# A change to a kernel

A Trainium2 kernel in raw Bass. Each change is traced through the code before it is run; then its result is given, and at the end why.

## The kernel

This version passes the check below. Parts that the changes do not touch are left out, as marked.

~~~python
import math
from contextlib import ExitStack
import numpy as np
import concourse.bass as bass
from concourse import mybir
F32 = mybir.dt.float32
BF16 = mybir.dt.bfloat16
U32 = mybir.dt.uint32
ALU = mybir.AluOpType
ACT = mybir.ActivationFunctionType
AX = mybir.AxisListType
B, S, D = 16, 512, 256
P = 128
T = S // P
KD = D // P
H, HD = 16, 16
PAIRS = H // 2
HALF = PAIRS // 2
M, W, R, CR = 16, 8, 8, 8
DFF = 4 * D
KF = DFF // P
I = 704
IH = I // 2
KI = -(-I // P)
IP = KI * P
BLK = 16
ALPHA, MIX, STEP_A = 3.0, 0.15, 6.0
QSCALE = MIX / math.sqrt(CR)
ROW = S + P
GROUPS = [(0, 0), (0, 1), (0, 2), (1, 0), (1, 1), (2, 0)]
NG = len(GROUPS)
HROWS = CR * NG
BROWS = 6
KROWS = 2 * (HROWS + BROWS)
SHIFT = 2
SROWS = KROWS + 2 * SHIFT
PAST = [S - P * (j + 1) for j in range(T - 1)]
PAST0 = [S + sum(PAST[:j]) for j in range(T - 1)]
PW = S + sum(PAST)
UNITS = [[0], [1, 2]]
MAXUNITS = [[(0, 3)], [(0, 2), (0, 0)], [(1, 3)], [(1, 2), (1, 0)], [(0, 1), (1, 1)]]
ROUND = 1.5 * 2.0 ** 23
FP4ROUND = 1.5 * 2.0 ** 22
TIES_DOWN = 1.0 - 2.0 ** -22
TWO_PI = float(np.nextafter(np.float32(2 * np.pi), np.float32(0)))
EPS = 1e-5
class Event:
    def __init__(self, sem, per, by=1):
        self.sem, self.per, self.by = sem, per, by
    def wait(self, eng, b, k=None):
        if isinstance(b, int) and b < 0:
            return
        k = self.per - 1 if k is None else k
        eng.wait_ge(self.sem, b * (self.per * self.by) + (k + 1) * self.by)
ORDER = dict(
    head=dict(
# ... lines 57 to 71 left out
        vector="""
# ... lines 73 to 75 left out
            pre:fr.11 pre:st.8 pre:fr.12 pre:fr.13 pre:cp.7 pre:wr.0 pre:st.9 pre:ws.1 pre:cp.8 pre:cp.9 pro:v.0
            pro:v.1 pre:st.10 pre:st.11 pre:fr.14 pre:cp.10 pro:mx.0.0.0 pro:mx.0.0.1 pro:mx.0.0.2 pro:mx.0.0.3
            pro:mx.0.0.4 pro:mx.0.1.0 pro:mx.0.1.1 pro:mx.0.1.2 pro:mx.0.1.3 pro:mx.0.1.4 pro:mx.0.2.0 pro:mx.0.2.1
            pro:mx.0.2.2 pro:mx.0.2.3 pro:mx.0.2.4 pro:mx.0.3.0 pro:mx.0.3.1 pre:cp.11 pre:st.12 pre:st.13 pre:st.14
            pre:cp.12 pre:st.15 pre:cp.13 pro:mx.0.3.2 pro:mx.0.3.3 pro:mx.0.3.4 pre:cp.14 pre:cp.15 pro:mfin.0 pre:mr
            pre:wr.1 pre:pooled pre:fr.15 pre:poolT first:mx.1.0.0 pre:modT pre:peak first:mx.1.0.1 pre:topk pro:xr
            pre:kw pre:ws.2 first:mx.1.0.2 first:mx.1.0.3 first:norm pro:xr2 pre:wr.2 first:mx.1.0.4 first:mx.1.1.0
            first:mx.1.1.1 first:mx.1.1.2 pre:soft first:proj.0 first:xq first:proj.1 first:xr first:v.0 first:proj.2
            first:xr2 first:mx.1.1.3 first:mx.1.1.4 first:muld.0.0 first:mx.1.2.0 first:mx.1.2.1 first:mx.1.2.2
            first:muld.0.1 first:mx.1.2.3 first:muld.1.0 first:muld.1.1 first:mx.1.2.4 first:mx.1.3.0 first:mx.1.3.1
            first:mx.1.3.2 first:mx.1.3.3 first:mx.1.3.4 first:mfin.1 first:muld.2.0 first:silu.0.0 first:muld.2.1
            first:silu.0.1 first:muld.3.0 pre:pad first:hq.0 first:muld.3.1 first:v.1 first:hr.0 first:silu.1.0
            first:silu.1.1 first:muld.4.0 first:hq.1 first:muld.4.1 first:silu.2.0 first:mx.0.0.0 first:silu.2.1
            first:muld.5.0 first:mx.0.0.1 first:mx.0.0.2 first:hq.2 first:mx.0.0.3 first:muld.5.1 first:hr.1
            first:mx.0.0.4 first:mx.0.1.0 first:dn.0 first:ctxt.0 first:muld.6.0 first:silu.3.0 first:mx.0.1.1
            first:mx.0.1.2 first:silu.3.1 first:hr.2 first:muld.6.1 first:mx.0.1.3 first:mx.0.1.4 first:mx.0.2.0
            first:muld.7.0 first:mx.0.2.1 first:ctxt.1 first:muld.7.1 first:mx.0.2.2 first:mx.0.2.3 first:mx.0.2.4
            first:mx.0.3.0 first:hq.3 first:mx.0.3.1 pre:join first:hr.3 first:mx.0.3.2 first:mx.0.3.3 first:ctxt.2
            first:dn.1 first:mx.0.3.4 first:mfin.0 first:dn.2 first:ctxt.3 first:dn.3
        """,
        tensor="""
            pre:arg.0 pre:sum.0 pre:sum.1 pre:arg.1 pre:arg.2 pre:arg.3 pre:arg.4 pre:arg.5 pre:sum.2 pre:sum.3
            pre:sum.4 pro:xT.0 pro:xT.1 pre:arg.6 pre:arg.7 pre:arg.8 pre:arg.9 pro:proj.0 pro:proj.1 pro:proj.2
            pre:sum.5 pre:arg.10 pre:arg.11 pre:sum.6 pre:arg.12 pre:arg.13 pre:sum.7 pre:sum.8 pre:arg.14 pro:v.0
            pro:v.1 pro:mx.0.0.0 pro:mx.0.0.1 pro:mx.0.0.2 pro:mx.0.0.3 pro:mx.0.0.4 pro:mx.0.1.0 pre:sum.9
            pro:mx.0.1.1 pro:mx.0.1.2 pro:mx.0.1.3 pro:mx.0.1.4 pre:sum.10 pro:mx.0.2.0 pro:mx.0.2.1 pro:mx.0.2.2
            pro:mx.0.2.3 pro:mx.0.2.4 pre:sum.11 pro:mx.0.3.0 pro:mx.0.3.1 pre:arg.15 pre:sum.12 pro:mx.0.3.2
            pre:sum.13 pro:mx.0.3.3 pro:mx.0.3.4 pre:sum.14 pre:sum.15 pro:mT.0 pre:sum.16 pre:sum.17 first:mx.1.0.0
            pre:poolT first:mx.1.0.1 pre:mod pre:gl pre:wide first:mx.1.0.2 first:mx.1.0.3 pre:kern first:mx.1.0.4
            first:mx.1.1.0 first:mx.1.1.1 first:mx.1.1.2 pre:wt.0 pre:wt.1 pre:join first:xT.0 first:xT.1 pre:wt.2
            pre:wt.3 pre:wt.4 pre:wt.5 pre:wt.6 pre:wt.7 pre:wt.8 first:proj.0 first:proj.1 first:v.0 pro:xqT
            first:proj.2 first:gu.0.0 first:mx.1.1.3 first:mx.1.1.4 first:gu.0.1 first:sc.0.0 first:mx.1.2.0
            first:sc.0.1 first:mx.1.2.1 first:mx.1.2.2 first:sc.0.2 first:sc.0.3 first:sc.0.4 first:mx.1.2.3
            first:sc.0.5 first:sc.1.0 first:sc.1.1 first:sc.1.2 first:sc.1.3 first:mx.1.2.4 first:mx.1.3.0
            first:sc.1.4 first:sc.1.5 first:sc.2.0 first:mx.1.3.1 first:mx.1.3.2 first:sc.2.1 first:mx.1.3.3
            first:mx.1.3.4 first:v.1 first:mT.1 first:sc.2.2 first:sc.2.3 first:sc.2.4 first:sc.2.5 first:sc.3.0
            first:sc.3.1 first:pv.0 first:sc.3.2 first:sc.3.3 first:gu.1.0 first:sc.3.4 first:sc.3.5 first:gu.1.1
            first:sc.4.0 first:sc.4.1 first:gu.2.0 first:sc.4.2 first:sc.4.3 first:gu.2.1 first:mx.0.0.0
            first:mx.0.0.1 first:sc.4.4 first:sc.4.5 first:tr.0.0 first:tr.0.1 first:sc.5.0 first:sc.5.1
            first:mx.0.0.2 first:pv.1 first:sc.5.2 first:sc.5.3 first:mx.0.0.3 first:mx.0.0.4 first:dn.0 first:sc.5.4
            first:ctxt.0 first:sc.5.5 first:sc.6.0 first:mx.0.1.0 first:gu.3.0 first:mx.0.1.1 first:gu.3.1
            first:mx.0.1.2 first:sc.6.1 first:xqT first:sc.6.2 first:ctxt.1 first:mx.0.1.3 first:mx.0.1.4 first:sc.6.3
            first:sc.6.4 first:pv.2 first:sc.6.5 first:mx.0.2.0 first:sc.7.0 first:sc.7.1 first:tr.1.0 first:mx.0.2.1
            first:sc.7.2 first:sc.7.3 first:mx.0.2.2 first:tr.1.1 first:mx.0.2.3 first:sc.7.4 first:sc.7.5
            first:tr.2.0 first:tr.2.1 first:mx.0.2.4 first:mx.0.3.0 first:dn.1 first:mx.0.3.1 first:pv.3
            first:mx.0.3.2 first:ctxt.2 first:mx.0.3.3 first:dn.2 first:mx.0.3.4 first:tr.3.0 first:tr.3.1
            first:ctxt.3 first:mT.0 first:dn.3
        """,
        scalar="""
            pre:rnd.0 pre:rnd.1 pre:rnd.2 pre:rnd.3 pre:rnd.4 pre:rnd.5 pro:xT.0 pre:sin.0 pre:sin.1 pre:sin.2
            pro:xT.1 pre:sin.3 pre:rnd.6 pro:proj.0 pre:rnd.7 pre:sin.4 pre:rnd.8 pre:sin.5 pre:rnd.9 pre:rnd.10
            pro:proj.1 pre:rnd.11 pre:rnd.12 pro:proj.2 pro:projm.0 pre:sin.6 pre:sin.7 pro:projm.1 pro:projm.2
            pre:rnd.13 pre:rnd.14 pre:rnd.15 pro:mT.0 pre:sin.8 pre:sin.9 pre:sin.10 pre:sin.11 pre:peak pre:sin.12
            pre:sin.13 pre:sin.14 pre:sin.15 pre:tanh pre:wt.0 pre:wt.1 pre:wt.2 pre:wt.3 pre:wt.4 first:xT.0
            first:xT.1 pre:wt.5 pre:wt.6 pre:wt.7 pre:wt.8 first:proj.0 pre:dexp first:proj.1 pro:xqT first:vcopy
            first:proj.2 first:silu.0.0 first:projm.0 first:sc.0.0 first:projm.1 first:sc.0.1 first:projm.2
            first:sc.0.2 first:sc.0.3 first:sc.0.4 first:sc.0.5 first:sc.1.0 first:sc.1.1 first:sc.1.2 first:sc.1.3
            first:sc.1.4 first:sc.1.5 first:silu.0.1 first:sc.2.0 first:sc.2.1 first:sc.2.2 first:sc.2.3 first:sc.2.4
            first:sc.2.5 first:mT.1 first:sc.3.0 first:sc.3.1 first:ctxe.0 first:sc.3.2 first:sc.3.3 first:sc.3.4
            first:silu.1.0 first:sc.3.5 first:silu.1.1 first:sc.4.0 first:sc.4.1 first:sc.4.2 first:sc.4.3
            first:silu.2.0 first:silu.2.1 first:sc.4.4 first:sc.4.5 first:sc.5.0 first:sc.5.1 first:tr.0.0
            first:tr.0.1 first:sc.5.2 first:sc.5.3 pre:join first:sc.5.4 first:sc.5.5 first:sc.6.0 first:ctxe.1
            first:dn.0 first:silu.3.0 first:silu.3.1 first:sc.6.1 first:sc.6.2 first:sc.6.3 first:sc.6.4 first:xqT
            first:sc.6.5 first:sc.7.0 first:sc.7.1 first:tr.1.0 first:sc.7.2 first:sc.7.3 first:sc.7.4 first:tr.1.1
            first:ctxe.2 first:sc.7.5 first:tr.2.0 first:tr.2.1 first:ctxe.3 first:dn.1 first:dn.2 first:tr.3.0
            first:tr.3.1 first:mT.0 first:dn.3
        """,
    ),
    mid=dict(
        sync="""
            T.0 load.1 T.1 T.2 xload T.3 mio.1 T.4 splitio T.5 load.0 T.6 T.7 fin mio.0
        """,
        gpsimd="""
            ln1 mul.0 lnb1 xnb mul.1 hq.0 mul.2 hr.0 projm.0 mul.3 hq.1 projm.1 hr.1 projm.2 xq xr mul.4 hq.2 mul.5
            ln2 hr.2 fin mul.6 hq.3 mul.7 hr.3
        """,
        vector="""
            out.0 out.1 ln1 muld.0.0 silu.0.0 lnc1 silu.0.1 muld.0.1 mx.1.0.0 lnb1 mx.1.0.1 mx.1.0.2 muld.1.0 mx.1.0.3
            silu.1.0 mx.1.0.4 mx.1.1.0 muld.1.1 mx.1.1.1 mx.1.1.2 mx.1.1.3 mx.1.1.4 muld.2.0 mx.1.2.0 mx.1.2.1 hq.0
            mx.1.2.2 mx.1.2.3 norm mx.1.2.4 mx.1.3.0 muld.2.1 mx.1.3.1 mx.1.3.2 mx.1.3.3 mx.1.3.4 muld.3.0 mfin.1 hr.0
            silu.1.1 f2.0 muld.3.1 proj.0 hq.1 f2.1 ctxt.0 proj.1 proj.2 muld.4.0 hr.1 xq muld.4.1 xr xr2 silu.2.0
            muld.5.0 silu.2.1 hq.2 v.0 v.1 muld.5.1 f2.2 hr.2 mx.0.0.0 mx.0.0.1 f2.3 ln2 mx.0.0.2 mx.0.0.3 muld.6.0
            silu.3.0 ctxt.1 muld.6.1 lnc2 lnb2 mx.0.0.4 mx.0.1.0 dn.0 silu.3.1 muld.7.0 mx.0.1.1 mx.0.1.2 mx.0.1.3
            mx.0.1.4 hq.3 muld.7.1 mx.0.2.0 mx.0.2.1 mx.0.2.2 mx.0.2.3 mx.0.2.4 dn.1 ctxt.2 hr.3 mx.0.3.0 mx.0.3.1
            dn.2 mx.0.3.2 mx.0.3.3 mx.0.3.4 mfin.0 ctxt.3 dn.3
        """,
        tensor="""
            cT out.0 out.1 sc.0.0 gu.0.0 sc.0.1 gu.0.1 sc.0.2 sc.0.3 mx.1.0.0 mx.1.0.1 sc.0.4 gu.1.0 sc.0.5 mx.1.0.2
            sc.1.0 hT sc.1.1 mx.1.0.3 sc.1.2 sc.1.3 mx.1.0.4 mx.1.1.0 sc.1.4 f1.0.0 mx.1.1.1 mx.1.1.2 f1.0.1 sc.1.5
            sc.2.0 mx.1.1.3 mx.1.1.4 f1.0.2 mx.1.2.0 mx.1.2.1 f1.0.3 mx.1.2.2 mx.1.2.3 sc.2.1 sc.2.2 pv.0 sc.2.3
            mx.1.2.4 mx.1.3.0 gu.1.1 mx.1.3.1 sc.2.4 xT.0 sc.2.5 sc.3.0 mx.1.3.2 xT.1 sc.3.1 ctxt.0 mx.1.3.3 mx.1.3.4
            f2.0 mT.1 sc.3.2 sc.3.3 proj.0 sc.3.4 proj.1 proj.2 sc.3.5 f2.1 sc.4.0 sc.4.1 f1.1.0 tr.0.0 f1.1.1 f1.1.2
            f1.1.3 sc.4.2 sc.4.3 gu.2.0 gu.2.1 sc.4.4 sc.4.5 v.0 sc.5.0 sc.5.1 v.1 f2.2 tr.0.1 sc.5.2 sc.5.3 f2.3
            sc.5.4 sc.5.5 mx.0.0.0 mx.0.0.1 pv.1 sc.6.0 mx.0.0.2 mx.0.0.3 gu.3.0 sc.6.1 ctxt.1 sc.6.2 sc.6.3 mx.0.0.4
            mx.0.1.0 sc.6.4 dn.0 sc.6.5 sc.7.0 gu.3.1 mx.0.1.1 pv.2 mx.0.1.2 sc.7.1 tr.1.0 mx.0.1.3 tr.1.1 mx.0.1.4
            tr.2.0 sc.7.2 sc.7.3 mx.0.2.0 dn.1 sc.7.4 mx.0.2.1 sc.7.5 tr.2.1 mx.0.2.2 ctxt.2 mx.0.2.3 mx.0.2.4 dn.2
            mx.0.3.0 mx.0.3.1 pv.3 mx.0.3.2 mx.0.3.3 xqT mx.0.3.4 tr.3.0 tr.3.1 ctxt.3 mT.0 dn.3
        """,
        scalar="""
            cT sc.0.0 vcopy silu.0.0 sc.0.1 silu.0.1 sc.0.2 sc.0.3 sc.0.4 sc.0.5 sc.1.0 hT silu.1.0 sc.1.1 sc.1.2
            sc.1.3 sc.1.4 sc.1.5 sc.2.0 f1.0.0 f1.0.1 f1.0.2 f1.0.3 sc.2.1 sc.2.2 sc.2.3 ctxe.0 sc.2.4 xT.0 sc.2.5
            silu.1.1 xT.1 sc.3.0 sc.3.1 mT.1 sc.3.2 sc.3.3 proj.0 projm.0 sc.3.4 proj.1 sc.3.5 proj.2 sc.4.0 sc.4.1
            projm.1 projm.2 tr.0.0 f1.1.0 f1.1.1 f1.1.2 f1.1.3 sc.4.2 sc.4.3 sc.4.4 sc.4.5 silu.2.0 gscopy sc.5.0
            sc.5.1 silu.2.1 sc.5.2 sc.5.3 sc.5.4 sc.5.5 tr.0.1 sc.6.0 ctxe.1 silu.3.0 sc.6.1 sc.6.2 sc.6.3 sc.6.4
            sc.6.5 sc.7.0 dn.0 silu.3.1 ctxe.2 sc.7.1 tr.1.0 tr.1.1 sc.7.2 sc.7.3 sc.7.4 sc.7.5 tr.2.0 dn.1 tr.2.1
            dn.2 ctxe.3 xqT tr.3.0 tr.3.1 mT.0 dn.3
        """,
    ),
# ... lines 184 to 241 left out
PARTS = dict(head=dict(pre=-2, pro=-1, first=0), mid=dict(mid=0), end=dict(last=B - 1, tail=B))
def engine_order(part, engine):
    steps = []
    for w in ORDER[part][engine].split():
        which, _, name = w.rpartition(":")
        steps.append((which or "mid", tuple(int(x) if x.isdigit() else x for x in name.split("."))))
    return steps
def psum_plan(orders, kinds, banks):
    uses = {p: [(w, u) for w, s in orders[p] for u in kinds(s)] for p in PARTS}
    place, before = {}, {}
# ... lines 252 to 268 left out
def c_uses(s):
    if s[0] == "hT" and len(s) == 2:
        return [s]
    n = {"cT": 2, "xqT": 2, "hT": 2, "gu": 2}.get(s[0], 1 if s[0] in ("pv", "ctxt", "out", "tr", "dn", "f1", "f2") else 0)
    return [s + (i,) for i in range(n)]
def b_uses(s):
    return [s] if s[0] in ("xT", "proj", "v", "mx", "mT") else []
def build(nc, x_d, w, out_d):
    with ExitStack() as ctx:
        def sb(name, shape, dt=F32):
            return ctx.enter_context(nc.sbuf_tensor(name, shape, dt))
        def sem(name):
            return ctx.enter_context(nc.semaphore(name))
        def event(name, per, by=1):
            return Event(sem(name), per, by)
        x_b = x_d.rearrange("b (t p) d -> b p t d", p=P)
        out_b_ = out_d.rearrange("b (t p) d -> b p t d", p=P)
        rows_d = nc.dram_tensor("kernel_rows", [B, H, ROW], F32, kind="Internal").ap()
        qs_d = nc.dram_tensor("q_parts", [P, NG, S], BF16, kind="Internal").ap()
        ks_d = nc.dram_tensor("k_parts", [P, NG, S], BF16, kind="Internal").ap()
        qb_d = nc.dram_tensor("q_bias_parts", [H, BROWS, S], BF16, kind="Internal").ap()
        kb_d = nc.dram_tensor("k_bias_parts", [H, BROWS, S], BF16, kind="Internal").ap()
        shift_d = nc.dram_tensor("shift_parts", [2, SHIFT, PAIRS, S], BF16, kind="Internal").ap()
# ... lines 292 to 304 left out
        mean_all, rstd_all = sb("mean_all", [P, B * T]), sb("rstd_all", [P, B * T])
# ... lines 306 to 310 left out
        QS = sb("QS", [P, H, S], BF16)
        KS = sb("KS", [P, PAIRS, S], BF16)
# ... lines 313 to 323 left out
        SLOT = 2 * I + IP
# ... lines 325 to 328 left out
        xqT = sb("xqT", [P, KD, S])
# ... lines 330 to 333 left out
        gs, gs_old = sb("gs", [P, T, D]), sb("gs_old", [P, T, D])
# ... lines 335 to 340 left out
        st = sb("st", [P, T, 6])
        mv = sb("mv", [P, T, 2])
        ve, rstd = sb("ve", [P, T]), sb("rstd", [P, T])
        ps = ctx.enter_context(nc.psum_tensor("ps", [P, 8, 512], F32))
        SC_BANKS, B_BANKS, C_BANKS = [0, 1], [6, 7], [2, 3, 4, 5]
        E = {}
# ... lines 347 to 360 left out
        NLOAD = 6
# ... lines 362 to 365 left out
        def inc(ins, name):
            ins.then_inc(E[name].sem, 1)
        orders = {e: {p: engine_order(p, e) for p in PARTS} for e in ORDER["mid"]}
        plans = [psum_plan(orders["tensor"], uses, banks) for uses, banks in ((b_uses, B_BANKS), (c_uses, C_BANKS))]
        def b_released(eng, u, b):
            if u[0] == "xT":
                E["a_xT"].wait(eng, b + 1, u[1])
            elif u[0] == "proj":
                E["v_res"].wait(eng, b + 1, u[1])
            elif u[0] == "v":
                E["v_v"].wait(eng, b + 1, u[1])
            elif u[0] == "mx":
                E["v_max"].wait(eng, b + 1 - u[1], (1 - u[1]) * 0 + u[1] * 20 + u[2] * 5 + u[3])
            elif u[0] == "mT":
                E["a_mT"].wait(eng, b + 1 - u[1], u[1])
# ... lines 381 to 404 left out
        def bank_for(ring, released, eng, u, which, b):
            place, before = plans[ring]
            if (which, u) in before:
                earlier, ago = before[which, u]
                released(eng, earlier, b + ago)
            return ps[:, place[which, u], :]
        def half_batch(half, b):
            return b + 1 - half
        def sync_steps(sp, part, at_batch):
            for which, s in orders["sync"][part]:
# ... lines 415 to 443 left out
                elif k == "load":
# ... lines 445 to 448 left out
                    if which == "pro":
                        sp.wait_ge(L["ready"], 3)
                        sp.wait_ge(L["ones"], 32)
                    d_split.wait(sp, hb)
                    pairs = slice(HALF * half, HALF * (half + 1))
# ... lines 454 to 473 left out
                elif k == "T":
# ... lines 475 to 481 left out
                    if which == "first" and p < 2:
                        sp.wait_ge(L["rows"], 16 * 5)
                    r = rows_d[b, 2 * p:2 * p + 2, :]
                    src = bass.AP(tensor=r.tensor, offset=r.offset, ap=[[1, P], [ROW, 2], [1, S]])
# ... lines 486 to 501 left out
        def tensor_steps(pe, part, at_batch):
# ... lines 503 to 505 left out
            for which, s in orders["tensor"][part]:
# ... lines 507 to 634 left out
                elif k == "tr":
                    _, t, i = s
                    if which == "first" and t == 0:
                        pe.wait_ge(L["pad"], 1)
                    E["g_hq"].wait(pe, b, t)
                    dst = c_bank(s + (0,))
# ... lines 641 to 701 left out
        def scalar_steps(act, part, at_batch):
# ... lines 703 to 705 left out
            for which, s in orders["scalar"][part]:
# ... lines 707 to 742 left out
                elif k == "sc":
# ... lines 744 to 750 left out
                    else:
                        if u == 1:
                            if p >= 4:
                                E["pe_pv"].wait(act, b, (p - 4) // 2)
                            else:
                                E["pe_pv"].wait(act, b - 1, (p + 4) // 2)
                                if which == "first":
                                    act.wait_ge(L["rows"], 16 * 5)
                        j = UNITS[uu - 1]
                        at, wd = PAST0[j[0]], sum(PAST[i] for i in j)
# ... lines 761 to 842 left out
        def vector_steps(dve, part, at_batch):
# ... lines 844 to 846 left out
            def fp4_scales(sc, src, n, name, bb_, k):
                inc(v.tensor_reduce(sc[:, 0, :], src.rearrange("p (a c) -> p a c", c=BLK), AX.X, ALU.max,
                                    apply_absolute_value=True), name)
                E[name].wait(dve, bb_, k)
                inc(v.tensor_scalar(sc[:, 1, :], sc[:, 0, :], 1.0 / 6.0, 1e-12, ALU.mult, ALU.max), name)
                E[name].wait(dve, bb_, k + 1)
                inc(v.reciprocal(sc[:, 2, :], sc[:, 1, :]), name)
                E[name].wait(dve, bb_, k + 2)
                inc(v.tensor_scalar(sc[:, 3, :], sc[:, 2, :], TIES_DOWN, None, ALU.mult), name)
            def fp4_exponents(z, m, name, bb_, k):
                inc(v.tensor_single_scalar(m.bitcast(U32), z.bitcast(U32), 0x7F800000, ALU.bitwise_and), name)
                E[name].wait(dve, bb_, k)
                inc(v.tensor_scalar(m, m, 1.0, FP4ROUND, ALU.max, ALU.mult), name)
            def fp4_round(z, m, name, bb_, k, whole):
                E[name].wait(dve, bb_, k - 1)
                inc(v.tensor_tensor(z, z, m, ALU.add), name)
                if whole:
                    E[name].wait(dve, bb_, k)
                    inc(v.tensor_tensor(z, z, m, ALU.subtract), name)
            def tokens_of(i, s):
                if which == "tail":
                    return 2 * i + s[1], range(2 * s[1], 2 * s[1] + 2)
                return i, range(T)
            def layernorm_statistics(y, i, s, ready):
                k, ts = tokens_of(i, s)
                tt = slice(ts[0], ts[-1] + 1)
                for t in ts:
                    if t in ready:
                        E[ready[t][0]].wait(dve, b - 1, ready[t][1])
                    ins = v.bn_stats(st[:, t, :], y[:, t, :])
                inc(ins, "v_bn")
# ... lines 878 to 884 left out
            def layernorm_center(y, g, i, s):
                k, ts = tokens_of(i, s)
                E["v_ve"].wait(dve, b - 1, k)
                for t in ts:
                    ins = v.scalar_tensor_tensor(y[:, t, :], y[:, t, :], mv[:, t, 0:1], g[:], ALU.subtract, ALU.mult)
                inc(ins, "v_c")
            def layernorm_finish(y, beta, i, s):
                k, ts = tokens_of(i, s)
                E["v_c"].wait(dve, b - 1, k)
                E["g_rstd"].wait(dve, b - 1, k)
                for t in ts:
                    ins = v.scalar_tensor_tensor(y[:, t, :], y[:, t, :], rstd[:, t:t + 1], beta[:], ALU.mult, ALU.add)
                inc(ins, "v_h")
            for which, s in orders["vector"][part]:
# ... lines 899 to 903 left out
                if k == "norm":
                    d_x.wait(dve, b + 1)
                    if which == "pro":
                        dve.wait_ge(L["mean"], 1)
                    at = (b + 1) * T
                    for t in range(T):
# ... lines 910 to 926 left out
                elif k == "v":
                    if which == "pro" and s[1] == 0:
                        dve.wait_ge(L["w_v"], 16 * len(loads["w_v"]))
                        dve.wait_ge(L["ready"], 3)
                    E["pe_v"].wait(dve, b + 1, s[1])
                    E["a_vcopy"].wait(dve, b)
# ... lines 933 to 967 left out
                elif k == "muld":
# ... lines 969 to 979 left out
                    v.scalar_tensor_tensor(blocks(Pr[:, p % 4, e, 0:S]), blocks(ps[:, SC_BANKS[n % len(SC_BANKS)], :]), 3e38,
                                           near, ALU.min, ALU.mult).then_inc(v_mul[e].sem, 1)
                elif k == "ctxt":
                    g = s[1]
# ... lines 984 to 1065 left out
        def gpsimd_steps(pool, part, at_batch):
            g = nc.gpsimd
            blocks = lambda a: a.rearrange("p (a c) -> p a c", c=BLK)
            for which, s in orders["gpsimd"][part]:
# ... lines 1070 to 1101 left out
                elif k == "xnb":
# ... lines 1103 to 1106 left out
                    E["v_y"].wait(pool, b - 1)
                    inc(g.tensor_tensor(xnb[:], xn[:], row["out_b"][:].unsqueeze(1).to_broadcast([P, T, D]), ALU.add),
                        "g_xnb")
                elif k == "hq":
# ... lines 1111 to 1117 left out
                    z = hs[t % 2][:, 0:I]
                    inc(g.tensor_tensor(blocks(z), blocks(hbuf[t % 2]), wide(sc_h[:, t % 2, 3, :]), ALU.mult), "g_hs")
                elif k == "hr":
                    t = s[1]
# ... lines 1122 to 1125 left out
                    E["g_hr"].wait(pool, b, t)
                    inc(g.tensor_tensor(blocks(z), blocks(z), wide(sc_h[:, t % 2, 1, :]), ALU.mult), "g_hq")
                elif k in ("ln1", "ln2"):
                    i = int(k == "ln2")
# ... lines 1130 to 1133 left out
                    E["v_ve"].wait(pool, b - 1, i)
                    inc(g.tensor_tensor(rstd[:, tt], ve[:, tt], minus_half[:, tt], ALU.pow), "g_rstd")
                elif k == "lnb1":
                    hf, tt = (s[1], slice(2 * s[1], 2 * s[1] + 2)) if which == "tail" else (0, slice(0, T))
                    E["v_h"].wait(pool, b - 1, hf)
                    d_out.wait(pool, b - 2)
                    bias = row["ffn_b2"][:].unsqueeze(1).to_broadcast([P, tt.stop - tt.start, D])
                    inc(g.tensor_tensor(y2[:, tt, :], hY[:, tt, :], bias, ALU.add), "g_hb2")
                elif k == "fin":
                    hf, tt = (s[1], slice(2 * s[1], 2 * s[1] + 2)) if which == "tail" else (0, slice(0, T))
                    x = xn if which == "tail" else hY
                    E["v_h"].wait(pool, b - 1, 2 + hf if which == "tail" else 1)
                    E["a_gs"].wait(pool, b - 1)
                    inc(g.tensor_tensor(y2[:, tt, :], y2[:, tt, :], gs_old[:, tt, :], ALU.mult), "g_mulg")
                    E["g_mulg"].wait(pool, b - 1, hf)
                    d_xr.wait(pool, b - 1)
                    inc(g.tensor_tensor(y2[:, tt, :], y2[:, tt, :], x[:, tt, :], ALU.add), "g_fin")
        NX = 4
        flat = lambda a: a.rearrange("p a e n -> p (a e n)")
        sins = flat(Pr[:])[:, 0:H * S].rearrange("p (h n) -> p h n", h=H)
        spare = flat(Pr[:])[:, H * S:H * S + NX * S].rearrange("p (i n) -> p i n", i=NX)
        dens = flat(Pr[:])[:, H * S:H * S + NX * S].rearrange("p (q n) -> p q n", q=4)
        soft = Tz[:].rearrange("p i e n -> p (i e) n")
        tokens = lambda a: a.rearrange("p t d -> p (t d)")
        x_in = [hY, y2, xnb, catT[:].rearrange("p k (c d) -> p (k c) d", d=D)]
        RB = T * B + 1
        by_batch = v_cur[:].rearrange("p t h d -> p (t h d)")[:, 0:B * RB]
        pooled = tokens(ctxn[0:B])[:, S + 2 * P:S + 4 * P]
        win, zeros = tokens(ctxn[:])[:, 0:S], tokens(ctxn[:])[:, S:S + 2 * P]
        WN, WH = KI * D, KI * D // 2
        slots, g_flat = slot[:].rearrange("p i n -> p (i n)"), gT[:].rearrange("p f n -> p (f n)")
        wz = [slots[:, 0:WN], slots[:, WN:2 * WN], g_flat[:, 0:WN]]
        wm = [slots[:, 2 * WN:2 * WN + WH], hqT[:]]
        mr_all, minus_ones = g_flat[:, WN:WN + B * T], g_flat[:, WN + B * T:WN + B * T + D]
        wg3, wu3 = (wz[i].rearrange("p (k d) -> p k d", d=D) for i in range(2))
        wd3 = wz[2].rearrange("p (k n) -> p k n", k=KD)
        nb = WN // BLK
        w_sc = tokens(gs_old[:])[:, 0:3 * 3 * nb].rearrange("p (i a n) -> p i a n", i=3, a=3)
        gw = tokens(gs[:])[:, 0:KD * D].rearrange("p (k n) -> p k n", k=KD)
        mw = tokens(gs[:])[:, KD * D:KD * D + KD * P].rearrange("p (k n) -> p k n", k=KD)
        basis = tokens(gs[:])[:, KD * D + KD * P:T * D]
        small = tokens(y2[0:B])
        freqs = Tz[0:6].rearrange("p i e n -> p (i e n)")
        pos = ctxT[0:6]
        amps = sb("amps", [P, H])
        mod_b, gate_b = sb("mod_b", [P, 1]), dth[0:1, :]
        ones_row, round_c = sb("ones_row", [1, H]), sb("round_c", [P, 1])
        pooledT, modT = sb("pooledT", [P, KD, B]), sb("modT", [P, B])
        kw = th[:].rearrange("p i n -> p (i n)")[:, 0:2 * H * B].rearrange("p (h i b) -> p h i b", h=H, i=2)
        p_st, p_mv = sb("p_st", [P, NX, T, 6]), sb("p_mv", [P, NX, T, 2])
        p_ve, p_rstd = sb("p_ve", [P, NX, T]), sb("p_rstd", [P, NX, T])
        gl3 = lambda i: small[:, i * H * M:(i + 1) * H * M].rearrange("p (h m) -> p h m", m=M)
        wide_w = Tz[0:B].rearrange("p i e n -> p (i e n)")
        tiny = sb("tiny", [B, 6, H])
        top8 = slots[0:B, 2 * WN + WH:2 * WN + WH + H * 8].rearrange("p (h k) -> p h k", k=8)
        sums, gl = ps[0:B, 4, 0:D], ps[0:B, 5, 0:H * M]
        poolT_ps, modT_ps = ps[:, 5, D:D + KD * B], ps[:, 5, D + KD * B:D + KD * B + B]
        wide_ps = ps[:, 5, D:D + H * B]
        kern, arg = ps[:, 0:4, :], lambda h: ps[:, h % NX, :]
        L = {n: sem("pro_" + n) for n in
             ["waves", "x0", "x1", "x2", "x3", "w_gate", "w_proj", "w_v", "w_rest", "c0", "c1", "c2", "basis",
              "zero", "iota", "stats", "var", "rstd", "scaled", "pool", "mr", "sums", "poolc", "wq", "wpool",
              "wtr", "wev", "arg", "mean", "rnd", "frac", "sin", "chain", "pe", "act", "kern", "tanh", "dens", "exp",
              "rows", "ones", "ready", "pad", "half"]}
        x_sem = [L["x0"], L["x1"], L["x2"], L["x3"]]
        chunks = lambda n: w[n].rearrange("(k p) n -> p k n", p=P)
        column = lambda n: w[n].rearrange("(p o) -> p o", o=1)
        every = lambda n, wd: w[n].rearrange("(o n) -> o n", o=1).to_broadcast([P, wd])
        full = (KI - 1) * P
        loads = dict(
            w_gate=[(gw, chunks("gate_w")), (mw, chunks("mod_w")), (gate_b, w["gate_b"].rearrange("(o n) -> o n", o=1)),
                    (mod_b[:], column("mod_b")), (amps[:], w["amps_t"]), (win, every("window", S))],
            w_proj=[(cq[:], chunks("cq_w")), (ck[:], chunks("ck_w")), (bw[:, :, 0:H], chunks("qmod_w")),
                    (bw[:, :, H:2 * H], chunks("kmod_w")), *[(bb[H * (2 * t + i):H * (2 * t + i + 1), :], column(n)) for t in range(T) for i, n in enumerate(("qmod_b", "kmod_b"))]],
            w_v=[(vw[:], chunks("v_w")), (row["v_b"][:], every("v_b", D))],
            w_rest=[(ow[:], chunks("out_w")), (w1[:], chunks("ffn_w1")), (w2[:], chunks("ffn_w2")), (b1[:], w["ffn_b1_t"])]
            + [(row[n][:], every(n, D)) for n in names if n != "v_b"],
            basis=[(basis[h * R:(h + 1) * R, h * M:(h + 1) * M], w["basis_t"][h]) for h in range(H)],
            c0=[(wg3[:, 0:KI - 1, :], w["w_gate"][0:full, :].rearrange("(k p) d -> p k d", p=P)),
                (wg3[0:I - full, KI - 1, :], w["w_gate"][full:I, :])],
            c1=[(wu3[:, 0:KI - 1, :], w["w_up"][0:full, :].rearrange("(k p) d -> p k d", p=P)),
                (wu3[0:I - full, KI - 1, :], w["w_up"][full:I, :])],
            c2=[(wd3[:, :, 0:I], chunks("w_down"))])
        N_MEMSETS = 9
# ... lines 1218 to 1221 left out
        QN, WP = 11, 4
        def prologue_sync(sp, s):
# ... lines 1224 to 1227 left out
            elif k == "px":
                n = s[1]
                if n >= NX:
                    sp.wait_ge(L["pool"], n - NX + 1)
                sp.dma_start(x_in[n % NX][:], x_b[n]).then_inc(x_sem[n % NX], 16)
            elif k == "ld":
                if s[1] == "basis":
# ... lines 1235 to 1237 left out
            elif k == "rz":
                sp.wait_ge(L["zero"], N_MEMSETS)
                sp.dma_start(rows_d.rearrange("b h n -> (b h) n").rearrange("(p a) n -> p a n", a=2)[:, :, S:ROW],
                             zeros.rearrange("p (a n) -> p a n", a=2)).then_inc(L["rows"], 16)
            elif k == "rows":
                sp.wait_ge(L["exp"], 1)
                for g in range(4):
                    sp.dma_start(rows_d[:, g::4, 0:S], dens[32 * g:32 * g + B]).then_inc(L["rows"], 16)
            elif k == "ones":
                sp.wait_ge(L["ready"], 1)
                sp.dma_start(qb_d[:, 0:3, :], KS[0:H, 0:3, :]).then_inc(L["ones"], 16)
                sp.dma_start(kb_d[:, 3:6, :], KS[0:H, 0:3, :]).then_inc(L["ones"], 16)
        def prologue_gpsimd(pool, s):
            g = nc.gpsimd
            k = s[0]
            if k == "ones":
                g.memset(KS[:].rearrange("p q s -> p (q s)"), 1.0).then_inc(L["ready"], 1)
                g.memset(QS[:].rearrange("p h s -> p (h s)").bitcast(F32), 0.0).then_inc(L["ready"], 1)
                g.memset(v_new[:].rearrange("p t h d -> p (t h d)"), 1.0).then_inc(L["ready"], 1)
            elif k == "half":
                g.memset(minus_half[:], -0.5).then_inc(L["half"], 1)
# ... lines 1259 to 1268 left out
            elif k == "rs":
                n = s[1]
                if n == 0:
                    pool.wait_ge(L["half"], 1)
                pool.wait_ge(L["var"], n + 1)
                g.tensor_tensor(p_rstd[:, n % NX, :], p_ve[:, n % NX, :], minus_half[:], ALU.pow).then_inc(L["rstd"], 1)
            elif k == "wm":
                _, i, a = s
# ... lines 1277 to 1283 left out
                g.tensor_tensor(z, z, w_sc[:, i, 0 if a else 2, :].unsqueeze(2).to_broadcast([P, nb, BLK]),
                                ALU.mult).then_inc(L["wpool"], 1)
        def prologue_vector(dve, s):
            v = nc.vector
            k = s[0]
            def link(ins, name, count):
                ins.then_inc(L[name], 1)
                dve.wait_ge(L[name], count)
            if k == "zero":
                v.memset(by_batch, 0.0).then_inc(L["zero"], 1)
                v.memset(zeros, 0.0).then_inc(L["zero"], 1)
                v.memset(ones_row[:], 1.0).then_inc(L["zero"], 1)
                v.memset(round_c[:], ROUND).then_inc(L["zero"], 1)
                v.memset(minus_ones, -1.0).then_inc(L["zero"], 1)
                v.memset(basis, 0.0).then_inc(L["zero"], 1)
                v.memset(wg3[I - full:P, KI - 1, :], 0.0).then_inc(L["zero"], 1)
                v.memset(wu3[I - full:P, KI - 1, :], 0.0).then_inc(L["zero"], 1)
                v.memset(wd3[:, :, I:IP], 0.0).then_inc(L["zero"], 1)
                dve.wait_ge(L["zero"], N_MEMSETS)
            elif k == "st":
                n = s[1]
                i = n % NX
                dve.wait_ge(x_sem[i], 16 * (n // NX + 1))
                if n >= NX:
                    dve.wait_ge(L["mean"], n - NX + 1)
                    dve.wait_ge(L["scaled"], n - NX + 1)
                for t in range(T):
                    ins = v.bn_stats(p_st[:, i, t, :], x_in[i][:, t, :])
                ins.then_inc(L["stats"], 1)
                dve.wait_ge(L["stats"], 2 * n + 1)
                v.tensor_copy(p_ve[:, i, :], p_st[:, i, :, 0])
                for t in range(T):
                    ins = v.bn_aggr(p_mv[:, i, t, :], p_st[:, i, t, :])
                ins.then_inc(L["stats"], 1)
                dve.wait_ge(L["stats"], 2 * n + 2)
                v.tensor_scalar(p_ve[:, i, :], p_mv[:, i, :, 1], EPS, None, ALU.add).then_inc(L["var"], 1)
            elif k == "cp":
                n = s[1]
                i = n % NX
                if n == 0:
                    dve.wait_ge(L["zero"], N_MEMSETS)
                dve.wait_ge(L["rstd"], n + 1)
                v.tensor_copy(mean_all[:, T * n:T * (n + 1)], p_mv[:, i, :, 0])
                v.tensor_copy(rstd_all[:, T * n:T * (n + 1)], p_rstd[:, i, :]).then_inc(L["mean"], 1)
                v.tensor_copy(by_batch[:, bass.ds(n * RB, T, step=B)], p_rstd[:, i, :]).then_inc(L["scaled"], 1)
            elif k == "fr":
                h = s[1]
                dve.wait_ge(L["rnd"], h + 1)
                v.scalar_tensor_tensor(sins[:, h, :], spare[:, h % NX, :], ROUND, arg(h), ALU.subtract, ALU.subtract
                                       ).then_inc(L["frac"], 1)
            elif k == "mr":
                dve.wait_ge(L["mean"], B)
                v.tensor_tensor(mr_all, mean_all[:], rstd_all[:], ALU.mult).then_inc(L["mr"], 1)
            elif k == "ws":
                i = s[1]
                z, sc = wz[i], [w_sc[:, i, a, :] for a in range(3)]
                n = QN * i
                dve.wait_ge(L[("c0", "c1", "c2")[i]], 16 * len(loads[("c0", "c1", "c2")[i]]))
                link(v.tensor_reduce(sc[0], z.rearrange("p (a c) -> p a c", c=BLK), AX.X, ALU.max,
                                     apply_absolute_value=True), "wq", n + 1)
                link(v.tensor_scalar(sc[1], sc[0], 1.0 / 6.0, 1e-12, ALU.mult, ALU.max), "wq", n + 2)
                link(v.reciprocal(sc[2], sc[1]), "wq", n + 3)
                link(v.tensor_scalar(sc[2], sc[2], TIES_DOWN, None, ALU.mult), "wq", n + 4)
                link(v.tensor_scalar(sc[0], sc[1], 1.0 if i == 1 else 0.5, None, ALU.mult), "wq", n + 5)
            elif k == "wr":
                i = s[1]
                dve.wait_ge(L["wpool"], WP * i + 1)
                for a in range(2):
                    z, m = wz[i][:, a * WH:(a + 1) * WH], wm[a]
                    n = QN * i + 5 + 3 * a
                    link(v.tensor_single_scalar(m.bitcast(U32), z.bitcast(U32), 0x7F800000, ALU.bitwise_and), "wq", n + 1)
                    link(v.tensor_scalar(m, m, 1.0, FP4ROUND, ALU.max, ALU.mult), "wq", n + 2)
                    link(v.tensor_tensor(z, z, m, ALU.add), "wq", n + 3)
            elif k == "pooled":
                dve.wait_ge(L["sums"], 1)
                v.tensor_scalar(pooled, sums, 1.0 / S, None, ALU.mult).then_inc(L["poolc"], 1)
            elif k == "poolT":
                dve.wait_ge(L["sums"], 2)
                v.tensor_copy(pooledT[:], poolT_ps.rearrange("p (k b) -> p k b", k=KD)).then_inc(L["poolc"], 1)
            elif k == "modT":
                dve.wait_ge(L["w_gate"], 16 * len(loads["w_gate"]))
                dve.wait_ge(L["pe"], 1)
                link(v.tensor_scalar(modT[:], modT_ps, mod_b[:, 0:1], None, ALU.add), "chain", 1)
            elif k == "peak":
                dve.wait_ge(L["pe"], 2)
                glv = gl.rearrange("p (h m) -> p h m", m=M)
                link(v.tensor_reduce(tiny[:, 0, :], glv, AX.X, ALU.max), "chain", 2)
                link(v.tensor_tensor(gl3(0), glv, tiny[:, 0, :].unsqueeze(2).to_broadcast([B, H, M]), ALU.subtract), "chain", 3)
            elif k == "topk":
                over = lambda a: a.unsqueeze(2).to_broadcast([B, H, M])
                dve.wait_ge(L["act"], 1)
                link(v.tensor_reduce(tiny[:, 1, :], gl3(0), AX.X, ALU.add), "chain", 4)
                link(v.reciprocal(tiny[:, 2, :], tiny[:, 1, :]), "chain", 5)
                link(v.tensor_tensor(gl3(1), gl3(0), over(tiny[:, 2, :]), ALU.mult), "chain", 6)
# ... lines 1378 to 1396 left out
            elif k == "soft":
                dve.wait_ge(L["tanh"], 1)
                dve.wait_ge(L["pe"], 3)
                link(v.tensor_scalar(soft, dens, 0.5, 0.5, ALU.mult, ALU.add), "chain", 17)
                for n in (18, 19):
                    for q in range(4):
                        ins = v.scalar_tensor_tensor(soft[:, q], kern[:, q], 0.0, soft[:, q], ALU.is_gt, ALU.subtract)
                    link(ins, "chain", n)
                v.tensor_tensor(soft, soft, win.unsqueeze(1).to_broadcast([P, 4, S]), ALU.mult).then_inc(L["dens"], 1)
            elif k == "pad":
                dve.wait_ge(L["wev"], len(weight_tiles) // 4)
                for i in range(2):
                    ins = v.memset(hs[i][:, I:IP], 0.0)
                ins.then_inc(L["pad"], 1)
            elif k == "join":
                dve.wait_ge(L["w_rest"], 16 * len(loads["w_rest"]))
        def prologue_tensor(pe, s):
# ... lines 1414 to 1431 left out
            elif k == "arg":
                h = s[1]
                if h >= NX:
                    pe.wait_ge(L["frac"], h - NX + 1)
                else:
                    pe.wait_ge(L["waves"], 32)
# ... lines 1438 to 1462 left out
            elif k == "kern":
                pe.wait_ge(L["frac"], H)
                pe.wait_ge(L["chain"], 16)
                pe.wait_ge(L["sin"], H)
                for h in range(H):
                    g = h % 4
                    ins = mm(ps[32 * g:32 * g + 32, h // 4, :], kw[:, h].rearrange("p i b -> p (i b)"), sins[:, h, :],
                             start=True, stop=True)
                ins.then_inc(L["kern"], 1)
            elif k == "wt":
                q = s[1]
                if q >= 2:
# ... lines 1475 to 1484 left out
                ins.then_inc(L["wtr"], 1)
            elif k == "join":
                pe.wait_ge(L["w_rest"], 16 * len(loads["w_rest"]))
        def prologue_scalar(act, s):
            af = nc.scalar.activation
            k = s[0]
            if k == "rnd":
                h = s[1]
                act.wait_ge(L["arg"], h + 1)
                if h >= NX:
                    act.wait_ge(L["frac"], h - NX + 1)
                elif h == 0:
                    act.wait_ge(L["zero"], N_MEMSETS)
                af(spare[:, h % NX, :], arg(h), ACT.Identity, bias=round_c[:, 0:1]).then_inc(L["rnd"], 1)
            elif k == "sin":
                h = s[1]
                act.wait_ge(L["frac"], h + 1)
                af(sins[:, h, :], sins[:, h, :], ACT.Sin, scale=-TWO_PI).then_inc(L["sin"], 1)
            elif k == "peak":
                act.wait_ge(L["chain"], 3)
                af(gl3(0), gl3(0), ACT.Exp).then_inc(L["act"], 1)
            elif k == "tanh":
                act.wait_ge(L["kern"], 1)
                af(dens, kern, ACT.Tanh, scale=STEP_A / 2).then_inc(L["tanh"], 1)
            elif k == "wt":
                q = s[1]
                act.wait_ge(L["wtr"], q + 1)
                for n in range(4 * q, 4 * q + 4):
                    _, (i, c, r) = weight_tiles[n]
                    wd = P if i == 2 or r < KI - 1 else I - full
                    dst = wdT[:, c, r * P:(r + 1) * P] if i == 2 else (wgT, wuT)[i][:, c, r * P:r * P + wd]
                    ins = af(dst, ps[:, 4 + q % 2, n % 4 * P:n % 4 * P + wd], ACT.Copy)
                ins.then_inc(L["wev"], 1)
            elif k == "dexp":
                act.wait_ge(L["dens"], 1)
                af(dens, soft, ACT.Exp).then_inc(L["exp"], 1)
            elif k == "join":
                act.wait_ge(L["w_rest"], 16 * len(loads["w_rest"]))
        def program(steps, eng):
            steps(eng, "head", PARTS["head"])
            with eng.Fori(1, B - 1) as b:
                steps(eng, "mid", dict(mid=b))
            steps(eng, "end", PARTS["end"])
        with nc.Block() as block:
            @block.sync
            def _(sp):
                program(sync_steps, sp)
                d_out.wait(sp, B - 1, 1)
            @block.gpsimd
            def _(pool):
                program(gpsimd_steps, pool)
            @block.vector
            def _(dve):
                program(vector_steps, dve)
            @block.tensor
            def _(pe):
                program(tensor_steps, pe)
            @block.scalar
            def _(act):
                program(scalar_steps, act)
def kernel(**inputs):
# ... lines 1546 to 1565 left out
    x_d = nc.dram_tensor("in_x", x.shape, F32, kind="ExternalInput").ap()
    w = {n: nc.dram_tensor("in_" + n, v.shape, F32, kind="ExternalInput").ap() for n, v in a.items()}
    out_d = nc.dram_tensor("out", x.shape, F32, kind="ExternalOutput").ap()
# ... lines 1569 to 1572 left out
~~~

## The check

Each version is built for the chip and then run in the instruction-level simulator with its race detector on. The run must end, and the outputs must be finite and agree with the reference within bounds. A version can fail by a data race, a semaphore race, a deadlock, NaN or inf, wrong values, a read of memory that it has not written, or a refusal by the build. The simulator fills memory that was never written with NaN and refuses most reads of bytes that still belong to an earlier tile.

## Change 1, to the kernel above

~~~diff
--- before.py
+++ after.py
@@ -123,22 +123,22 @@
         """,
         scalar="""
             pre:rnd.0 pre:rnd.1 pre:rnd.2 pre:rnd.3 pre:rnd.4 pre:rnd.5 pro:xT.0 pre:sin.0 pre:sin.1 pre:sin.2
-            pro:xT.1 pre:sin.3 pre:rnd.6 pro:proj.0 pre:rnd.7 pre:sin.4 pre:rnd.8 pre:sin.5 pre:rnd.9 pre:rnd.10
-            pro:proj.1 pre:rnd.11 pre:rnd.12 pro:proj.2 pro:projm.0 pre:sin.6 pre:sin.7 pro:projm.1 pro:projm.2
-            pre:rnd.13 pre:rnd.14 pre:rnd.15 pro:mT.0 pre:sin.8 pre:sin.9 pre:sin.10 pre:sin.11 pre:peak pre:sin.12
-            pre:sin.13 pre:sin.14 pre:sin.15 pre:tanh pre:wt.0 pre:wt.1 pre:wt.2 pre:wt.3 pre:wt.4 first:xT.0
-            first:xT.1 pre:wt.5 pre:wt.6 pre:wt.7 pre:wt.8 first:proj.0 pre:dexp first:proj.1 pro:xqT first:vcopy
-            first:proj.2 first:silu.0.0 first:projm.0 first:sc.0.0 first:projm.1 first:sc.0.1 first:projm.2
-            first:sc.0.2 first:sc.0.3 first:sc.0.4 first:sc.0.5 first:sc.1.0 first:sc.1.1 first:sc.1.2 first:sc.1.3
-            first:sc.1.4 first:sc.1.5 first:silu.0.1 first:sc.2.0 first:sc.2.1 first:sc.2.2 first:sc.2.3 first:sc.2.4
-            first:sc.2.5 first:mT.1 first:sc.3.0 first:sc.3.1 first:ctxe.0 first:sc.3.2 first:sc.3.3 first:sc.3.4
-            first:silu.1.0 first:sc.3.5 first:silu.1.1 first:sc.4.0 first:sc.4.1 first:sc.4.2 first:sc.4.3
-            first:silu.2.0 first:silu.2.1 first:sc.4.4 first:sc.4.5 first:sc.5.0 first:sc.5.1 first:tr.0.0
-            first:tr.0.1 first:sc.5.2 first:sc.5.3 pre:join first:sc.5.4 first:sc.5.5 first:sc.6.0 first:ctxe.1
-            first:dn.0 first:silu.3.0 first:silu.3.1 first:sc.6.1 first:sc.6.2 first:sc.6.3 first:sc.6.4 first:xqT
-            first:sc.6.5 first:sc.7.0 first:sc.7.1 first:tr.1.0 first:sc.7.2 first:sc.7.3 first:sc.7.4 first:tr.1.1
-            first:ctxe.2 first:sc.7.5 first:tr.2.0 first:tr.2.1 first:ctxe.3 first:dn.1 first:dn.2 first:tr.3.0
-            first:tr.3.1 first:mT.0 first:dn.3
+            pro:xT.1 pre:sin.3 pre:rnd.6 pre:st.5 pro:proj.0 pre:rnd.7 pre:sin.4 pre:rnd.8 pre:sin.5 pre:rnd.9
+            pre:st.7 pre:rnd.10 pro:proj.1 pre:rnd.11 pre:rnd.12 pro:proj.2 pro:projm.0 pre:st.9 pre:sin.6 pre:sin.7
+            pro:projm.1 pro:projm.2 pre:rnd.13 pre:rnd.14 pre:st.11 pre:rnd.15 pro:mT.0 pre:sin.8 pre:st.13 pre:sin.9
+            pre:sin.10 pre:sin.11 pre:st.15 pre:peak pre:sin.12 pre:sin.13 pre:sin.14 pre:sin.15 pre:tanh pre:wt.0
+            pre:wt.1 pre:wt.2 pre:wt.3 pre:wt.4 first:xT.0 first:xT.1 pre:wt.5 pre:wt.6 pre:wt.7 pre:wt.8 first:proj.0
+            pre:dexp first:proj.1 pro:xqT first:vcopy first:proj.2 first:silu.0.0 first:projm.0 first:sc.0.0
+            first:projm.1 first:sc.0.1 first:projm.2 first:sc.0.2 first:sc.0.3 first:sc.0.4 first:sc.0.5 first:sc.1.0
+            first:sc.1.1 first:sc.1.2 first:sc.1.3 first:sc.1.4 first:sc.1.5 first:silu.0.1 first:sc.2.0 first:sc.2.1
+            first:sc.2.2 first:sc.2.3 first:sc.2.4 first:sc.2.5 first:mT.1 first:sc.3.0 first:sc.3.1 first:ctxe.0
+            first:sc.3.2 first:sc.3.3 first:sc.3.4 first:silu.1.0 first:sc.3.5 first:silu.1.1 first:sc.4.0
+            first:sc.4.1 first:sc.4.2 first:sc.4.3 first:silu.2.0 first:silu.2.1 first:sc.4.4 first:sc.4.5
+            first:sc.5.0 first:sc.5.1 first:tr.0.0 first:tr.0.1 first:sc.5.2 first:sc.5.3 pre:join first:sc.5.4
+            first:sc.5.5 first:sc.6.0 first:ctxe.1 first:dn.0 first:silu.3.0 first:silu.3.1 first:sc.6.1 first:sc.6.2
+            first:sc.6.3 first:sc.6.4 first:xqT first:sc.6.5 first:sc.7.0 first:sc.7.1 first:tr.1.0 first:sc.7.2
+            first:sc.7.3 first:sc.7.4 first:tr.1.1 first:ctxe.2 first:sc.7.5 first:tr.2.0 first:tr.2.1 first:ctxe.3
+            first:dn.1 first:dn.2 first:tr.3.0 first:tr.3.1 first:mT.0 first:dn.3
         """,
     ),
     mid=dict(
@@ -1149,6 +1149,8 @@
                     d_xr.wait(pool, b - 1)
                     inc(g.tensor_tensor(y2[:, tt, :], y2[:, tt, :], x[:, tt, :], ALU.add), "g_fin")
         NX = 4
+        ACT_STATS = [5, 7, 9, 11, 13, 15]
+        junk = gs
         flat = lambda a: a.rearrange("p a e n -> p (a e n)")
         sins = flat(Pr[:])[:, 0:H * S].rearrange("p (h n) -> p h n", h=H)
         spare = flat(Pr[:])[:, H * S:H * S + NX * S].rearrange("p (i n) -> p i n", i=NX)
@@ -1194,7 +1196,7 @@
              ["waves", "x0", "x1", "x2", "x3", "w_gate", "w_proj", "w_v", "w_rest", "c0", "c1", "c2", "basis",
               "zero", "iota", "stats", "var", "rstd", "scaled", "pool", "mr", "sums", "poolc", "wq", "wpool",
               "wtr", "wev", "arg", "mean", "rnd", "frac", "sin", "chain", "pe", "act", "kern", "tanh", "dens", "exp",
-              "rows", "ones", "ready", "pad", "half"]}
+              "rows", "ones", "ready", "pad", "half", "rowsum", "rowsq"]}
         x_sem = [L["x0"], L["x1"], L["x2"], L["x3"]]
         chunks = lambda n: w[n].rearrange("(k p) n -> p k n", p=P)
         column = lambda n: w[n].rearrange("(p o) -> p o", o=1)
@@ -1307,15 +1309,20 @@
                 if n >= NX:
                     dve.wait_ge(L["mean"], n - NX + 1)
                     dve.wait_ge(L["scaled"], n - NX + 1)
+                if n in ACT_STATS:
+                    dve.wait_ge(L["rowsq"], ACT_STATS.index(n) + 1)
+                    v.tensor_scalar(p_ve[:, i, :], p_st[:, i, :, 2], 1.0 / D, EPS, ALU.mult, ALU.add).then_inc(L["var"], 1)
+                    return
+                k2 = 2 * sum(m not in ACT_STATS for m in range(n))
                 for t in range(T):
                     ins = v.bn_stats(p_st[:, i, t, :], x_in[i][:, t, :])
                 ins.then_inc(L["stats"], 1)
-                dve.wait_ge(L["stats"], 2 * n + 1)
+                dve.wait_ge(L["stats"], k2 + 1)
                 v.tensor_copy(p_ve[:, i, :], p_st[:, i, :, 0])
                 for t in range(T):
                     ins = v.bn_aggr(p_mv[:, i, t, :], p_st[:, i, t, :])
                 ins.then_inc(L["stats"], 1)
-                dve.wait_ge(L["stats"], 2 * n + 2)
+                dve.wait_ge(L["stats"], k2 + 2)
                 v.tensor_scalar(p_ve[:, i, :], p_mv[:, i, :, 1], EPS, None, ALU.add).then_inc(L["var"], 1)
             elif k == "cp":
                 n = s[1]
@@ -1323,7 +1330,10 @@
                 if n == 0:
                     dve.wait_ge(L["zero"], N_MEMSETS)
                 dve.wait_ge(L["rstd"], n + 1)
-                v.tensor_copy(mean_all[:, T * n:T * (n + 1)], p_mv[:, i, :, 0])
+                if n in ACT_STATS:
+                    v.tensor_scalar(mean_all[:, T * n:T * (n + 1)], p_st[:, i, :, 0], 1.0 / D, None, ALU.mult)
+                else:
+                    v.tensor_copy(mean_all[:, T * n:T * (n + 1)], p_mv[:, i, :, 0])
                 v.tensor_copy(rstd_all[:, T * n:T * (n + 1)], p_rstd[:, i, :]).then_inc(L["mean"], 1)
                 v.tensor_copy(by_batch[:, bass.ds(n * RB, T, step=B)], p_rstd[:, i, :]).then_inc(L["scaled"], 1)
             elif k == "fr":
@@ -1500,6 +1510,23 @@
                 h = s[1]
                 act.wait_ge(L["frac"], h + 1)
                 af(sins[:, h, :], sins[:, h, :], ACT.Sin, scale=-TWO_PI).then_inc(L["sin"], 1)
+            elif k == "st":
+                n = s[1]
+                i, m = n % NX, ACT_STATS.index(n)
+                act.wait_ge(x_sem[i], 16 * (n // NX + 1))
+                if n >= NX:
+                    act.wait_ge(L["mean"], n - NX + 1)
+                if m:
+                    act.wait_ge(L["rowsq"], m)
+                for t in range(T):
+                    ins = af(junk[:, t, :], x_in[i][:, t, :], ACT.Copy, accum_out=p_st[:, i, t, 0:1])
+                ins.then_inc(L["rowsum"], 1)
+                act.wait_ge(L["rowsum"], 2 * m + 1)
+                af(p_st[:, i, :, 1], p_st[:, i, :, 0], ACT.Copy, scale=-1.0 / D).then_inc(L["rowsum"], 1)
+                act.wait_ge(L["rowsum"], 2 * m + 2)
+                for t in range(T):
+                    ins = af(junk[:, t, :], x_in[i][:, t, :], ACT.Square, bias=p_st[:, i, t, 1:2], accum_out=p_st[:, i, t, 2:3])
+                ins.then_inc(L["rowsq"], 1)
             elif k == "peak":
                 act.wait_ge(L["chain"], 3)
                 af(gl3(0), gl3(0), ACT.Exp).then_inc(L["act"], 1)
~~~

### Trace

1. The hunks, in order.
 - The scalar head order gains `pre:st.5`, `.7`, `.9`, `.11`, `.13` and `.15`. The vector, tensor and sync orders stay as they were.
 - `ACT_STATS = [5, 7, 9, 11, 13, 15]` is added, and `junk = gs`, an SBUF tile `[P, 4, 256]`.
 - Semaphores `rowsum` and `rowsq` are added.
 - Vector `st` has a short branch for those n, reading `p_st[..., 2]` and writing `p_ve`. The `stats` counts use `k2`.
 - Vector `cp` derives the mean from `p_st[..., 0]`.
 - Scalar `st` makes a Copy with a sum, a scale by -1/D, and a Square with a sum. It touches `x_in[i]`, `p_st[:, i, :, 0:3]` and `junk`.

2. Semaphore counts.
 - `k2` for n=0..4 is 0, 2, 4, 6, 8. For n=6 it is 10 (0..4 counted), for n=8 it is 12, for n=14 it is 18. Each unchanged n adds two to `stats`, so waits `k2 + 1` and `k2 + 2` match.
 - `rowsum` gets 2 per trip: m=0 waits 1, 2; m=3 waits 7, 8; m=5 waits 11, 12.
 - `rowsq` gets 1 per trip, and vector waits for index+1: 1 for n=5, 6 for n=15. Scalar is the only incrementer of both. The counts agree.

3. Arithmetic. The Copy sum gives Σx in column 0. Column 1 is -Σx/D. Square with that bias sums (x-mean)² in column 2, and vector forms `1.0 / D` times it plus EPS. `mean_all` is Σx/D. The values are right. Scalar's [P,1] bias pointer and accumulator output are supported, and all operands are fp32 in SBUF. The read of column 0 waits for `rowsum` 2m+1, and the read of column 1 as bias waits for 2m+2.

4. Can scalar overwrite `p_st` while vector still reads the slot? For n=5, slot 1 was read by n=1's `bn_aggr`. Scalar waits `mean >= 2`, raised by `cp.1`, later on the vector queue than `st.1`, which itself waited for its `stats`. For n=9 the wait is `mean >= 6`, from the copy after the one that reads `p_st[:, 1, :, 0]` in `cp.5`; VectorE is a strict FIFO. Slots 1 and 3 hold only scalar batches from n=5 on. The slots are protected.

5. Which bytes does `junk` cover? The aliases of `gs` are:
 - `gw = tokens(gs[:])[:, 0:KD * D]`, columns 0:512;
 - `mw`, columns 512:768;
 - `basis`, columns 768:1024.
 Scalar writes `junk[:, t, :]` for t=0..3, which is columns 0:256, 256:512, 512:768 and 768:1024, all 128 partitions. Every byte of the three weight areas is written, twice per trip.

6. Are those areas live at that time? `loads["w_gate"]` sends `gate_w` to `gw` and `mod_w` to `mw`. `loads["basis"]` sends the diagonal blocks to `basis`, with zeros from `v.memset(basis, 0.0)` between them. The tensor order has `pre:mod pre:gl pre:wide` after `pre:sum.17`. The bodies of those matmuls are left out, but the weights of the gate, mod and basis have no other printed home. The batch sums need all 16 batches, so these uses follow every scalar `st`.

7. Is the DMA into `gw` and `mw` ordered with the scalar writes? Scalar `st.5` waits on `x_sem[1]` at 32, on `mean` at 2, then on `rowsum`. None of these is `w_gate` or `basis`. The printed wait on `w_gate` is in vector `modT`, after `st.15`/`cp.15`, so the `mean` chain does not carry it. The Trainium skill's page on DMA bandwidth and descriptors says two DMAs through the same engine are not ordered, and that the completion semaphore shows that data has landed. In the other direction, a sync wait that covers the scalar writes, on `rowsq` for example, would be needed before the loads; that name is new, and the sync code is unchanged. An indirect order could come from sync holding the load until `pool`, fed by later statistics, had covered the scalar batch. The sync order and the `ld` body are partly left out, so the exact issue place is unseen. `px` waits reach only `n - NX + 1` = 12, which cannot cover `st.13` or `st.15`. Two unordered writers of `gw`, `mw` and `basis` therefore stand in the printed code.

8. If the loads happened to land first, would the result survive? No. `basis` zeros are set before scalar's `rnd.0`, which waits `zero >= N_MEMSETS`; the first `junk[:, 3, :]` write replaces them with x, and only diagonal blocks could be reloaded. This write is ordered after the memset, so here the fault is one of values.

9. Does the new order of steps end? Scalar `st.9` sits before `rnd.13`, and vector needs `fr.13` ahead of its `st.9`. Scalar `st.9` needs only `mean >= 6` and the x load, so that closes. Scalar `st.11` follows `rnd.14`, which needs tensor `arg.14`, behind `sum.8`; `cp.8` precedes vector `st.11`, so that closes too.

10. `st.13`: scalar has `pre:rnd.15 pro:mT.0 pre:sin.8 pre:st.13`. Tensor issues `pro:mT.0` after `pre:sum.15`, and vector has `pre:cp.11 pre:st.12 pre:st.13` long before `pre:cp.15` and `pro:mfin.0`. Vector `st.13` now waits `rowsq >= 5`, which needs scalar to pass `pro:mT.0`. The bodies of the scalar and tensor `mT` steps are left out. By its role in `b_released` (`E["a_mT"].wait`), the scalar step frees the bank that tensor's `mT.0` fills, so it should wait for that tensor step. That in turn should follow `mfin.0` on vector, behind the blocked `st.13`. A cycle vector → scalar → tensor → vector is strongly indicated. In a run it is reached only after `st.5`, `st.7`, `st.9` and `st.11` have written `junk`.

11. `st.5` and `st.7` on vector lie in omitted order lines, so whether they come before `cp.4` or `cp.6` cannot be settled. If `st.5` precedes `cp.4`, tensor's `sum.4` before `arg.6`, and scalar's `rnd.6` before `st.5`, might close an earlier cycle.

12. Weighing. Three faults were found: unordered DMA and scalar writes to `gs`, lost weights and zeros, and a probable cycle at `st.13`. The `gs` conflict starts with the first scalar statistics trip, before `st.13` can stall, and the race detector does not need the values. Forecast: the run should fail first by a data race on `gs`; a hang is the main alternative, as the cycle would end any run that continued.

Verdict before the run: it fails with a data race (chance of passing: 2 in 100).

### Result

The version failed with a data race.

~~~text
RaceCondition: Single-core race (core 0)
WRITE(gs) without proper synchronization with prior op WRITE(gs) that updates pro_w_gate to 16, but this WRITE only waited on pro_w_gate >= 0. The prior op is SDMA packets on HWDGE queue of SP (qSPDynamicHW) engines 0,1,2,3,4,5,6,7,8,9,10,11,12,13,14,15 (#23 on engine 0).
Prior Instruction I-79 :  SP DMACopy out=[dt.float32@gs_set:[[1024, 128], [256, 2], [1, 256]]] in=[dt.float32@in_gate_w_set:[[256, 128], [32768, 2], [1, 256]]] queue=qSPDynamicHW mode=Copy oob_is_err=True cce_op=AluOpType.bypass single_packet=False ant_dge_precooked=True  update:S[pro_w_gate]+=16
Current Instruction I-5820 : ACT Activation wait:S[pro_mean]>=2 out=[dt.float32@gs_set:[[1024, 128], [1, 256]], dt.float32@p_st_set+24:[[96, 128], [1, 1]]] in=[dt.float32@y2_set:[[1024, 128], [1, 256]], 0, 1, 0] func=ActivationFunctionType.Copy 
~~~

## Trying a fix

Steps 5 and 7 found this: I-79 is the SP load into `gs` raising `pro_w_gate` to 16; I-5820 is the first scalar Copy into `junk`, waiting only for `pro_mean` 2. Step 10's probable cycle needs curing too, hence another buffer and earlier statistics.

~~~diff
--- before.py
+++ after.py
@@ -123,9 +123,9 @@
         """,
         scalar="""
-            pre:rnd.0 pre:rnd.1 pre:rnd.2 pre:rnd.3 pre:rnd.4 pre:rnd.5 pro:xT.0 pre:sin.0 pre:sin.1 pre:sin.2
-            pro:xT.1 pre:sin.3 pre:rnd.6 pre:st.5 pro:proj.0 pre:rnd.7 pre:sin.4 pre:rnd.8 pre:sin.5 pre:rnd.9
-            pre:st.7 pre:rnd.10 pro:proj.1 pre:rnd.11 pre:rnd.12 pro:proj.2 pro:projm.0 pre:st.9 pre:sin.6 pre:sin.7
-            pro:projm.1 pro:projm.2 pre:rnd.13 pre:rnd.14 pre:st.11 pre:rnd.15 pro:mT.0 pre:sin.8 pre:st.13 pre:sin.9
-            pre:sin.10 pre:sin.11 pre:st.15 pre:peak pre:sin.12 pre:sin.13 pre:sin.14 pre:sin.15 pre:tanh pre:wt.0
+            pre:rnd.0 pre:rnd.1 pre:rnd.2 pre:rnd.3 pre:rnd.4 pre:rnd.5 pre:st.5 pre:st.7 pro:xT.0 pre:sin.0 pre:sin.1
+            pre:sin.2 pro:xT.1 pre:sin.3 pre:rnd.6 pro:proj.0 pre:rnd.7 pre:sin.4 pre:rnd.8 pre:sin.5 pre:rnd.9
+            pre:rnd.10 pro:proj.1 pre:rnd.11 pre:rnd.12 pro:proj.2 pro:projm.0 pre:st.9 pre:sin.6 pre:sin.7
+            pro:projm.1 pro:projm.2 pre:rnd.13 pre:rnd.14 pre:st.11 pre:rnd.15 pre:st.13 pre:st.15 pro:mT.0 pre:sin.8
+            pre:sin.9 pre:sin.10 pre:sin.11 pre:peak pre:sin.12 pre:sin.13 pre:sin.14 pre:sin.15 pre:tanh pre:wt.0
             pre:wt.1 pre:wt.2 pre:wt.3 pre:wt.4 first:xT.0 first:xT.1 pre:wt.5 pre:wt.6 pre:wt.7 pre:wt.8 first:proj.0
             pre:dexp first:proj.1 pro:xqT first:vcopy first:proj.2 first:silu.0.0 first:projm.0 first:sc.0.0
@@ -1151,5 +1151,5 @@
         NX = 4
         ACT_STATS = [5, 7, 9, 11, 13, 15]
-        junk = gs
+        junk = xqT[:].rearrange("p k (c d) -> p (k c) d", d=D)
         flat = lambda a: a.rearrange("p a e n -> p (a e n)")
         sins = flat(Pr[:])[:, 0:H * S].rearrange("p (h n) -> p h n", h=H)
~~~

No printed prologue line uses `xqT` before `pro:xqT`, and its 1024 columns hold `junk`; `peak`'s wait on `chain` 3 orders the later write after the last Square. `st.13` and `st.15` now precede `mT.0`, and `st.5` and `st.7` precede the projection steps, so the likely cycles open. The risks are a left-out alias of `xqT`, a cycle through left-out vector lines, and a missing same-engine wait around `p_st`. A pass is more likely than not. Chance of passing: 72 in 100.

The patched version passed the check.

The run confirms that the patched version passes (it was not run on a chip). `junk` in `xqT` cures the race; that no left-out line uses `xqT` earlier was a guess. No run tested the order hunk alone. Moving `st.13` and `st.15` breaks step 10's likely cycle; "the likely cycles" overstates step 11, which found only a possible one. Moving `st.5` and `st.7` is not shown to be needed.

## Why change 1 failed

The rule that decides the case is the race detector's: an engine's write to bytes that an earlier SP DMA writes must be ordered behind that DMA's completion by a wait, direct or through other semaphores. Before the change no scalar statistics step wrote `gs`, so its loads needed no order against one.

A chip would be harmed: even with the DMA landed first, the Copies at t=0 and t=1 replace `gate_w`, and those at t=2 and t=3 replace `mod_w` and `basis`, before `pre:mod` and `pre:gl` can use them (not run; the bodies of those matmuls are left out).

The trace in hindsight. The forecast was right. Step 7 decided it, with step 5 giving the overlap. The result settles the doubt of step 7 about where the load is issued: it is unordered with the scalar write. Steps 6, 7 and 10 rested on left-out bodies, and step 10 on the role of `mT`. The cycle of step 10 was not reached in the failing run, and no run shows it; the patched version avoids it, since `pre:st.13` and `pre:st.15` now precede `pro:mT.0`. Step 11's doubt stays open: the patched version moves `st.5` and `st.7`, so its pass does not say whether their old places would have hung.

To carry over. When a discarded elementwise output is pointed at an existing buffer, list every alias of that buffer and its DMA loads over the whole phase, and check that the new write and each load are ordered one after the other, directly or through other semaphores, and that no later reader needs what the new write replaces.
